# A change to a kernel

A Trainium2 kernel in raw Bass. Each change is traced through the code before it is run; then its result is given, and at the end why.

## The inputs

From the reference program:

~~~python
kernel_name = 'mk_cond_resid_d4_seqx_r4_c012d0'
~~~

The reference program's inputs, by name, type and shape:

~~~text
x: float32 [64, 64, 512]
itok_B_0_15: int32 [64]
itok_B_0_6: int32 [64]
itok_Bx257_0_4111: int32 [64, 257]
itok_B_37_3939: int32 [64]
itok_B_0_7: int32 [64]
fside_8xS_0: float32 [8, 64]
L0_cond_W: float32 [16, 512, 512]
L0_cond_b: float32 [16, 512]
L1_cond_W: float32 [512, 512]
L1_cond_A: float32 [8, 16, 512]
L1_cond_Bm: float32 [8, 512, 16]
L1_cond_scalings: float32 [8]
L2_cond_Wq: float32 [512, 512]
L2_cond_Wk: float32 [256, 512]
L2_cond_Wv: float32 [256, 512]
L2_cond_Wo: float32 [512, 512]
L2_cond_q_norm_scale: float32 [64]
L2_cond_k_norm_scale: float32 [64]
L2_cond_k_blocks: float32 [4112, 4, 16, 64]
L2_cond_v_blocks: float32 [4112, 4, 16, 64]
L3_cond_weights: float32 [8, 64, 64]
~~~

## The kernel

This version passes the check below. Parts that the changes do not touch are left out, as marked.

~~~python
import concourse.bass as bass
from concourse import mybir
from contextlib import ExitStack
F32 = mybir.dt.float32
F32R = mybir.dt.float32r
I32 = mybir.dt.int32
ALU = mybir.AluOpType
ACT = mybir.ActivationFunctionType
AX = mybir.AxisListType
NB, T, D = 64, 64, 512
P = 128
DC = D // P
NP = NB // 2
NE, NA, RANK, NS = 16, 8, 16, 8
H, G, HD = 8, 4, 64
GP = G // 2
BLK, NSLOT, NBLK = 16, 257, 4112
WIN = 256
NK = WIN + T
KVD = 2 * G * HD
WSLOT = (WIN + T) // BLK + 1
WHALF = (WSLOT + 1) // 2
NWIN = 254
RUNS = T // BLK + 1
NRUN = NB * RUNS
REAL_COLS = (0, 12, 12 + RUNS * BLK, 12 + RUNS * BLK + NRUN, 13 + RUNS * BLK + NRUN)
REALS = REAL_COLS[4] + 2 * HD
PREP_STEP = NP - 22
MERGE_PARTS = 4
ROW_STEP = NP - 5
EPS = 1e-6
NONE = 60000
BIG = float(2.0 ** 100)
NEGLEN = WIN + WSLOT * BLK
BITS = 9
PAIR = 2
ROWLEN = NK + 2 ** BITS
KV_SLOTS = 8
KV_AHEAD = 2
KV_EARLY = 4
PACE = 3
PV_INCS = 1
WARM, WARM_X, WARM_T, WARM_Q, WARM_KEYS = 9, 6, 6, 24, 26
OWN = P
BANK = 512
# ... lines 46 to 50 left out
def build(nc, a):
    ctx = ExitStack()
    with ctx:
        def sb(name, shape, dt=F32, scope=ctx):
            return scope.enter_context(nc.sbuf_tensor(name, shape, dt))
        def sem(name):
            return ctx.enter_context(nc.semaphore(name))
        old_pairs = a["kvrows"].rearrange("(q r) n -> q (r n)", r=PAIR)
        new_rows = nc.dram_tensor("new_rows", (NB * T, KVD), F32).ap()
        x2_dram = nc.dram_tensor("x2_dram", (NP, P, D), F32).ap()
        q_dram = nc.dram_tensor("q_dram", (NB, P, GP * P), F32).ap()
        writer = nc.dram_tensor("writer", (NBLK, BLK), I32).ap()
        tok_dram = nc.dram_tensor("tok_dram", (NB, RUNS * BLK), F32).ap()
        blk_dram = nc.dram_tensor("blk_dram", (NB, RUNS), F32).ap()
# ... lines 65 to 93 left out
        cnt = sb("cnt", [P, 3])
        wr_idx = sb("wr_idx", [P, 3], I32)
        table_i = sb("table_i", [P, WHALF, BLK], I32)
        win_both = sb("win_both", [P, WHALF], I32)
        rows = [sb(f"rows{i}", [P, ROWLEN]) for i in range(2)]
        shifted = sb("shifted", [P, ROWLEN])
        bits = sb("bits", [P, BITS])
        none_i = sb("none_i", [P, NBLK * BLK // P], I32)
        ring = sb("ring", [P, KV_SLOTS * 3 * KVD])
        w0 = ring[:, 0:4 * DC * D].rearrange("p (s n) -> p s n", s=4)
        xt = ring[:, XT0:ROT0].rearrange("p (s c t) -> p s c t", s=2, c=DC)
        rot_a, rot_b, rot = (ring[:, ROT0 + 12 * HD * i:ROT0 + 12 * HD * (i + 1)].rearrange("p (g d) -> p g d", d=HD) for i in range(3))
        tab = ring[:, TAB0:CS0].rearrange("p (s w f n) -> p s w f n", s=2, w=2, f=4)
        cs = ring[:, CS0:].rearrange("p (s n) -> p s n", s=2)
        kv = ring[:, :].rearrange("p (s c n) -> p s c n", s=KV_SLOTS, c=3)
        x_in = sb("x_in", [P, 2, D])
        bias_in = sb("bias_in", [P, 2, D])
        xb = x_in
        x1 = sb("x1", [P, 2, D])
        xam = sb("xam", [P, 2, P])
        x2 = sb("x2", [P, 2, D])
        sq = sb("sq", [P, 12, HD])
        ss = sb("ss", [P, 2, 12])
        rms = sb("rms", [P, 2, 12])
        q_rot = sb("q_rot", [P, 2, D])
        kv_out = sb("kv_out", [P, 2, KVD])
        q_t = sb("q_t", [P, 2, 2, DC, T])
        stage = sb("stage", [P, DC * (2 * D + KVD)])
        w1_stage = stage[:, 0:DC * D].rearrange("p (c n) -> p c n", c=DC)
        wqkv_stage = stage[:, DC * D:].rearrange("p (c n) -> p c n", c=DC)
        wo_stage = w1_stage
        tok_row = stage[:, 0:NRUN * BLK].rearrange("p (r o) -> p r o", o=BLK)
        with ExitStack() as first:
            w1_hi, w1_lo = (sb(n, [P, DC, D], F32R, first) for n in ("w1_hi", "w1_lo"))
            wqkv_hi, wqkv_lo = (sb(n, [P, DC, D + KVD], F32R, first) for n in ("wqkv_hi", "wqkv_lo"))
            lora_a = sb("lora_a", [P, DC, P], F32, first)
            lora_b = sb("lora_b", [P, D], F32, first)
            x1t = sb("x1t", [P, DC, P], F32, first)
            x1t_hi, x1t_lo, x2t_hi, x2t_lo = (sb(n, [P, DC, P], F32R, first) for n in ("x1t_hi", "x1t_lo", "x2t_hi", "x2t_lo"))
        q_in = sb("q_in", [P, 4, GP, P])
        wo_hi, wo_lo = (sb(n, [P, DC, D], F32R) for n in ("wo_hi", "wo_lo"))
        kt = sb("kt", [P, 2, GP, T + NK])
        big = sb("big", [P, 2 * 2 * G * NK])
        sm = big[:, 0:2 * G * NK].rearrange("p (s g n) -> p s g n", s=2, g=G)
        prob = big[:, 2 * G * NK:].rearrange("p (s n) -> p s n", s=2)
        mask = sb("mask", [P, 2, T + NK])
        neg_max = sb("neg_max", [P, 2, G])
        row_sum = sb("row_sum", [P, 2, G])
        recip = sb("recip", [P, 2, G])
        pt = sb("pt", [P, 2, 2, 2, P])
        pt2 = sb("pt2", [P, 2, P])
        ot_hi, ot_lo = (sb(n, [P, 2, DC, P], F32R) for n in ("ot_hi", "ot_lo"))
        x2_in, x3, x4 = x_in, bias_in, x1
        bd = sb("bd", [P, 2, P])
        sbias = sb("sbias", [P, 2, 1])
        banks = ctx.enter_context(nc.psum_tensor("banks", [P, 8 * BANK], F32))
        ps = [banks[:, BANK * i:BANK * (i + 1)] for i in range(8)]
        ps_l0, ps_t2, ps_t3, ps_t1, ps_q, ps_kv, ps_la, ps_l1 = ps
        ps_s = [banks[:, n:n + NK] for n in S0]
        ps_kt, ps_pt, ps_pt2, ps_x = ps[3], ps[4:6], ps[6][:, 0:GP * P], ps[7]
        ps_o = ps[6][:, GP * P:2 * GP * P]
        ps_last, ps_mix = ps[0:2], ps[2:4]
        ld_ids, ld_small, ld_ident, ld_la, ld_w1, ld_lb, ld_wq, ld_wkv, ld_late, ld_wo = (sem(n) for n in (
            "ld_ids", "ld_small", "ld_ident", "ld_la", "ld_w1", "ld_lb", "ld_wq", "ld_wkv", "ld_late", "ld_wo"))
        cols_i, win_idx_ready, win_loaded = sem("cols_i"), sem("win_idx_ready"), sem("win_loaded")
        dv = sem("dv")
        pool_set, gains_ready = sem("pool_set"), sem("gains_ready")
        runs_stored, runs_loaded, none_stored = sem("runs_stored"), sem("runs_loaded"), sem("none_stored")
        merged_ready, writer_stored, table_loaded = sem("merged_ready"), sem("writer_stored"), sem("table_loaded")
        rows_ready, idx_t, idx_ready = sem("rows_ready"), sem("idx_t"), sem("idx_ready")
        ld_in = [sem(f"ld_in{i}") for i in range(2)]
        ld_xt = [sem(f"ld_xt{i}") for i in range(2)]
        ld_w0 = [sem(f"ld_w0{i}") for i in range(4)]
        ld_first, ld_rope = sem("ld_first"), sem("ld_rope")
        l0_done, t1_done, la_done, h_done = sem("l0_done"), sem("t1_done"), sem("la_done"), sem("h_done")
        t2_done, qkv_done, t3_done = sem("t2_done"), sem("qkv_done"), sem("t3_done")
        x1_ready, xam_ready, x2_ready = sem("x1_ready"), sem("xam_ready"), sem("x2_ready")
        ss_ready, ab_ready = sem("ss_ready"), sem("ab_ready")
        wo_hi_ready, wo_lo_ready, othi_ready = sem("wo_hi_ready"), sem("wo_lo_ready"), sem("othi_ready")
        w_hi_ready, w1_lo_ready, wqkv_lo_ready = sem("w_hi_ready"), sem("w1_lo_ready"), sem("wqkv_lo_ready")
        x1hi_ready, x1lo_ready, x2hi_ready, x2lo_ready = (sem(n) for n in ("x1hi_ready", "x1lo_ready", "x2hi_ready", "x2lo_ready"))
        x1t_ready, qt_ready, sqv_ready = sem("x1t_ready"), sem("qt_ready"), sem("sqv_ready")
        xb_ready, tab_ready, rms_a, rms_ready = sem("xb_ready"), sem("tab_ready"), sem("rms_a"), sem("rms_ready")
        rot_sum, rot_ready = sem("rot_sum"), sem("rot_ready")
        kv_done, sqk_ready, v_ready, k_last, q_last = (sem(n) for n in ("kv_done", "sqk_ready", "v_ready", "k_last", "q_last"))
        st_x2 = [sem(f"st_x2{i}") for i in range(2)]
        st_kv = [sem(f"st_kv{i}") for i in range(2)]
        st_q = [sem(f"st_q{i}") for i in range(2)]
        ld_q = [sem(f"ld_q{i}") for i in range(4)]
        ld_pair = [sem(f"ld_pair{i}") for i in range(2)]
        g_old = [sem(f"g_old{i}") for i in range(KV_SLOTS)]
        g_new = [sem(f"g_new{i}") for i in range(KV_SLOTS)]
        s_shared, s_done, kt_done, pt_done, pv_done = sem("s_shared"), sem("s_done"), sem("kt_done"), sem("pt_done"), sem("pv_done")
        wo_done, l3_done = sem("wo_done"), sem("l3_done")
        ld_mask = sem("ld_mask")
        mask_ready, sm_ready, recip_ready = sem("mask_ready"), sem("sm_ready"), sem("recip_ready")
        pt0_ready, pt1_ready, pt2_ready, ot_ready = sem("pt0_ready"), sem("pt1_ready"), sem("pt2_ready"), sem("ot_ready")
        x3_ready, x4_ready = sem("x3_ready"), sem("x4_ready")
        e_ready, kt_ready, prob_ready = sem("e_ready"), sem("kt_ready"), sem("prob_ready")
        st_out = [sem(f"st_out{i}") for i in range(2)]
        SMALL_DMAS = 2
        IN_DMAS = 5
        TOK_PARTS = 4
        PAIR_DMAS = 5
        def loop(eng, step, slots, first, end, last):
            for n in range(first):
                step(n, n // slots, n % slots)
            with eng.Fori(first // slots, last // slots) as j:
                for s in range(slots):
                    step(j * slots + s, j, s)
            for n in range(last, end):
                step(n, n // slots, n % slots)
        COLUMN_PARTS, WHOLE = ((0, D // 2), (D // 2, D)), ((0, D),)
        def is_last(pair):
            return isinstance(pair, int) and pair == NP - 1
        def on(n, lag, count):
            return not isinstance(n, int) or 0 <= n - lag < count
        def wait(eng, semaphore, value):
            if not isinstance(value, int) or value > 0:
                eng.wait_ge(semaphore, value)
        waits_passed = {"pool": sem("pool_waits_passed"), "dve": sem("dve_waits_passed")}
        def wait_alone(eng, name, semaphore, value):
            wait(eng, semaphore, value)
            if not isinstance(value, int):
                eng.sem_inc(waits_passed[name], 1)
        block = ctx.enter_context(nc.Block())
        @block.sync
        def _(sp):
# ... lines 222 to 312 left out
            def load_queries(b, s):
                wait(sp, s_done, b * G - 3 * G if not isinstance(b, int) or b >= 4 else 0)
                if isinstance(b, int) and b == NB - 2:
                    sp.wait_ge(st_q[1], NP // 2 * 16)
                sp.dma_start(q_in[:, s, :, :].rearrange("p g m -> p (g m)"),
                             q_dram[bass.ds(b, 1)].rearrange("o p n -> (o p) n")).then_inc(ld_q[s], 16)
# ... lines 319 to 321 left out
                if on(b, -2, NB):
                    load_queries(b + 2, (s + 2) % 4)
                if s % 2 == 0 and on(b, 6, NB):
                    k, t = (b // 2 if isinstance(b, int) else j * 2 + s // 2) - 3, 1 - s // 2
                    for i, (n0, n1) in enumerate(COLUMN_PARTS if is_last(k) else WHOLE):
                        sp.wait_ge(x4_ready, k + 1 + i)
                        sp.dma_start(a["out"][bass.ds(k, 1), :, n0:n1].rearrange("o p d -> (o p) d"), x4[:, t, n0:n1]).then_inc(st_out[t], 16)
                if s % 2 == 0 and on(b, 2, NB):
                    k, t = (b // 2 if isinstance(b, int) else j * 2 + s // 2) - 1, 1 - s // 2
                    wait(sp, x4_ready, k - 1)
                    sp.dma_start(x2_in[:, t, :], x2_dram[bass.ds(k, 1)].rearrange("o p d -> (o p) d")).then_inc(ld_pair[t], 16)
                    for h in range(2):
                        u = sp.value_load(ids_sb[0:1, 1, bass.ds(k * 2 + h, 1)], min_val=0, max_val=NS - 1)
                        sp.dma_start(bd[T * h:T * h + T, t, T * h:T * h + T],
                                     a["w3"][bass.ds(u, 1)].rearrange("o c d -> (o c) d")).then_inc(ld_pair[t], 16)
                        sp.dma_start(sbias[T * h:T * h + T, t, :],
                                     a["b3"][bass.ds(u, 1)].rearrange("o d n -> (o d) n")).then_inc(ld_pair[t], 16)
            loop(sp, phase_two, 4, 8, NB + 6, NB - 4)
            for t in range(2):
                sp.wait_ge(st_out[t], (NP // 2 + (len(COLUMN_PARTS) - 1 if t == (NP - 1) % 2 else 0)) * 16)
                sp.wait_ge(st_kv[t], NP // 2 * 16)
            sp.wait_ge(writer_stored, 48)
            sp.wait_ge(none_stored, 16)
        @block.gpsimd
        def _(pool):
            nc.gpsimd.memset(none_i[:, :], NONE).then_inc(pool_set, 1)
            nc.gpsimd.memset(neg_half[:, :], -0.5).then_inc(pool_set, 1)
            pool.wait_ge(win_idx_ready, 1)
            for w in range(2):
                pool.indirect_dma_start(out=win_i[:, w, :], out_offset=None, in_=a["windows"],
                                        in_offset=bass.IndirectOffsetOnAxis(ap=icol[:, 4 + w:5 + w], axis=0)).then_inc(win_loaded, 16)
            def store_writers():
                pool.wait_ge(none_stored, 16)
                pool.wait_ge(merged_ready, 1)
                for m in range(3):
                    n = P if m < 2 else NB
                    pool.indirect_dma_start(out=writer, out_offset=bass.IndirectOffsetOnAxis(ap=wr_idx[0:n, m:m + 1], axis=0),
                                            in_=merged_i[0:n, m, :], in_offset=None,
                                            bounds_check=NBLK - 1, oob_is_err=False).then_inc(writer_stored, 16)
            def load_writers(w0, w1):
                pool.wait_ge(writer_stored, 48)
                pool.wait_ge(cols_i, 1)
                for w in range(w0, min(w1, WHALF)):
                    pool.indirect_dma_start(out=table_i[:, w, :], out_offset=None, in_=writer,
                                            in_offset=bass.IndirectOffsetOnAxis(ap=win_both[:, w:w + 1], axis=0)).then_inc(
                                                table_loaded, 16)
            def sum_x_bias(k, j, s):
                pool.wait_ge(ld_in[s], IN_DMAS * 16 * (j + 1) - (2 * 16 if isinstance(s, int) and s == 0 else 0))
                nc.gpsimd.tensor_tensor(xb[:, s, :], x_in[:, s, :], bias_in[:, s, :], ALU.add).then_inc(xb_ready, 1)
            SIDE = {PREP_STEP + 3 * MERGE_PARTS: store_writers}
            for n in range(3):
                SIDE[PREP_STEP + 3 * MERGE_PARTS + 1 + n] = lambda n=n: load_writers(4 * n, 4 * n + 4)
            def phase_one(k, j, s):
                if on(k, 2, NP):
                    pool.wait_ge(ss_ready, k - 1)
                    nc.gpsimd.tensor_tensor(rms[:, s, :], ss[:, s, :], neg_half[:, :], ALU.pow).then_inc(rms_ready, 1)
                    pool.wait_ge(ab_ready, k - 1)
                    wait(pool, rot_ready, k - 2)
                    nc.gpsimd.tensor_tensor(rot[:, :, :], rot_a[:, :, :], rot_b[:, :, :], ALU.add).then_inc(rot_sum, 1)
                    pool.wait_ge(rot_sum, k - 1)
                    pool.wait_ge(rms_ready, k - 1)
                    wait(pool, t3_done, k - 3)
                    wait(pool, st_kv[s], 16 * (j - 1))
                    nc.gpsimd.tensor_tensor(q_rot[:, s, :].rearrange("p (g d) -> p g d", d=HD), rot[:, 0:8, :],
                                            rms[:, s, 0:8].unsqueeze(2).to_broadcast([P, 8, HD]), ALU.mult)
                    nc.gpsimd.tensor_tensor(kv_out[:, s, 0:256].rearrange("p (g d) -> p g d", d=HD), rot[:, 8:12, :],
                                            rms[:, s, 8:12].unsqueeze(2).to_broadcast([P, 4, HD]), ALU.mult).then_inc(rot_ready, 1)
                if isinstance(k, int) and k == 2:
# ... lines 390 to 392 left out
                if on(k, 0, NP):
                    wait(pool, ab_ready, k - 1)
                    if isinstance(k, int) and k == 0:
                        pool.wait_ge(ld_rope, 2 * 16)
                    nc.gpsimd.tensor_tensor(tab[:, s, :, :, :].rearrange("p w f n -> p w (f n)"),
                                            gains[:, :, :, :].rearrange("p w f n -> p w (f n)"),
                                            cs[:, s, :].unsqueeze(1).to_broadcast([P, 2, P]), ALU.mult).then_inc(tab_ready, 1)
# ... lines 400 to 403 left out
            def gather_old(b):
                s = b % KV_SLOTS
                if b >= KV_SLOTS:
                    pool.wait_ge(pv_done, PV_INCS * (b - KV_SLOTS + 1))
                if s == ROT0 // (3 * KVD) and b < KV_SLOTS:
                    pool.wait_ge(q_last, 1)
                n = b - KV_AHEAD - PACE + 1
                if n >= 0:
                    pool.wait_ge(s_done, G * n + 2)
                pool.indirect_dma_start(out=kv[:, s, 0:PAIR, :].rearrange("p c n -> p (c n)"), out_offset=None, in_=old_pairs,
                                        in_offset=bass.IndirectOffsetOnAxis(ap=idx[:, b, 0:1], axis=0)).then_inc(g_old[s], 16)
            def gather_first():
                pool.wait_ge(idx_ready, 1)
                pool.wait_ge(l0_done, NP)
                for b in range(KV_EARLY):
                    gather_old(b)
            SIDE[NP - 1] = gather_first
            loop(pool, phase_one, 2, 4, NP + 1, PREP_STEP)
            def last_pow(g0, g1, count):
                t = (NP - 1) % 2
                pool.wait_ge(ss_ready, count)
                nc.gpsimd.tensor_tensor(rms[:, t, g0:g1], ss[:, t, g0:g1], neg_half[:, g0:g1], ALU.pow).then_inc(rms_ready, 1)
            last_pow(8, 12, NP)
            pool.wait_ge(h_done, NP)
            pool.wait_ge(qkv_done, NP)
            nc.gpsimd.memset(bd[:, :, :], 0.0).then_inc(pool_set, 1)
            last_pow(0, 8, NP + 1)
            pool.wait_ge(rot_ready, NP - 1)
            pool.wait_ge(tab_ready, NP)
            def gather_new(b):
# ... lines 434 to 437 left out
                if n > 0:
                    pool.wait_ge(pt_done, 3 * n)
                pool.indirect_dma_start(out=kv[0:OWN, s, 2, :], out_offset=None, in_=new_rows,
                                        in_offset=bass.IndirectOffsetOnAxis(ap=idx[0:OWN, b, 3:4], axis=0)).then_inc(g_new[s], 16)
                pool.wait_ge(g_old[s], 16 * (b // KV_SLOTS + 1))
                for c in range(2):
# ... lines 444 to 447 left out
                    if n >= 0 and c == 1:
                        pool.wait_ge(prob_ready, G * n + 2)
                    pool.indirect_dma_start(out=kv[:, s, c, :], out_offset=None, in_=new_rows,
                                            in_offset=bass.IndirectOffsetOnAxis(ap=idx[:, b, 1 + c:2 + c], axis=0),
                                            bounds_check=NB * T - 1, oob_is_err=False).then_inc(g_new[s], 16)
            for s in range(2):
                pool.wait_ge(st_kv[s], NP // 2 * 16)
            gather_new(0)
            for b in range(1, NB):
                gather_new(b)
                if KV_EARLY <= b + KV_AHEAD < NB:
                    gather_old(b + KV_AHEAD)
        @block.tensor
        def _(pe):
            def keep_warm(count):
                for _ in range(count):
                    nc.tensor.transpose(ps_l0[:, 0:P], ident[:, :], ident[:, :])
            def warm_up(count):
                for _ in range(count):
                    nc.tensor.matmul(ps_l1[:, 0:P], none_i[:, 0:P].bitcast(F32), none_i[:, P:2 * P].bitcast(F32), start=True, stop=True)
            def experts(k, j, s):
                pe.wait_ge(ld_xt[s], 16 * (j + 1))
# ... lines 470 to 477 left out
                for c in range(DC):
# ... lines 479 to 481 left out
                    for h in range(2):
                        last = nc.tensor.matmul(ps_l0[T * h:T * h + T, :], xt[:, s, c, T * h:T * h + T],
                                                w0[:, 2 * s + h, c * D:(c + 1) * D], start=(c == 0), stop=(c == DC - 1))
                last.then_inc(l0_done, 1)
                if isinstance(k, int) and k == 0:
                    warm_up(WARM_X)
            def transpose_x2(k, r):
                pe.wait_ge(x2_ready, k)
                wait(pe, x2lo_ready, k - 1)
                for c in range(DC):
                    last = nc.tensor.transpose(ps_t2[:, c * P:(c + 1) * P], x2[:, r, c * P:(c + 1) * P], ident[:, :])
                last.then_inc(t2_done, 1)
            def project_inputs(k):
                if isinstance(k, int) and k == NP:
# ... lines 496 to 498 left out
                    for ps_out, n0, done in ((ps_kv, D, kv_done), (ps_q, 0, qkv_done)):
                        for x_part, w_part in ((x2t_hi, wqkv_hi), (x2t_hi, wqkv_lo), (x2t_lo, wqkv_hi)):
                            if x_part is x2t_lo:
                                pe.wait_ge(x2lo_ready, k)
                            for c in range(DC):
                                last = nc.tensor.matmul(ps_out[:, :], x_part[:, c, :], w_part[:, c, n0:n0 + D],
                                                        start=(c == 0 and x_part is x2t_hi and w_part is wqkv_hi),
                                                        stop=(c == DC - 1 and x_part is x2t_lo))
                        last.then_inc(done, 1)
                elif on(k, 1, NP):
                    pe.wait_ge(x2hi_ready, k)
# ... lines 510 to 513 left out
                    for ps_out, n0 in ((ps_q, 0), (ps_kv, D)):
                        if isinstance(k, int) and k == 1 and n0 == D:
                            pe.wait_ge(w_hi_ready, 3)
                        for c in range(DC):
                            nc.tensor.matmul(ps_out[:, :], x2t_hi[:, c, :], wqkv_hi[:, c, n0:n0 + D], start=(c == 0), stop=False)
                    pe.wait_ge(x2lo_ready, k)
                    if isinstance(k, int) and k == 1:
                        pe.wait_ge(wqkv_lo_ready, 1)
                    for ps_out, n0 in ((ps_q, 0), (ps_kv, D)):
                        if isinstance(k, int) and k == 1 and n0 == D:
                            pe.wait_ge(wqkv_lo_ready, 2)
                        for c in range(DC):
                            nc.tensor.matmul(ps_out[:, :], x2t_lo[:, c, :], wqkv_hi[:, c, n0:n0 + D], start=False, stop=False)
                        for c in range(DC):
                            last = nc.tensor.matmul(ps_out[:, :], x2t_hi[:, c, :], wqkv_lo[:, c, n0:n0 + D], start=False, stop=(c == DC - 1))
                    last.then_inc(qkv_done, 1)
            def transpose_queries(k, s):
                if isinstance(k, int) and k == NP + 1:
                    pe.wait_ge(q_last, 1)
                else:
                    pe.wait_ge(rot_ready, k - 1)
                wait(pe, qt_ready, k - 2)
                for c in range(DC):
                    last = nc.tensor.transpose(ps_t3[:, c * P:(c + 1) * P], q_rot[:, s, c * P:(c + 1) * P], ident[:, :])
                last.then_inc(t3_done, 1)
            def phase_one(k, j, s):
                r = 1 - s
# ... lines 541 to 549 left out
                if isinstance(k, int) and k == NP - 1:
                    pe.wait_ge(rows_ready, 1)
                    pe.wait_ge(xam_ready, NP - 1)
                    for c in range(2):
                        nc.tensor.transpose(ps_la[:, (1 + c) * P:(2 + c) * P], rows[0][:, c:WIN:PAIR], ident[:, :])
                    nc.tensor.transpose(ps_la[:, P + WIN:], rows[0][:, WIN:WIN + P], ident[:, :]).then_inc(idx_t, 1)
                if on(k, 2, NP) and not (isinstance(k, int) and k == NP):
                    transpose_queries(k, s)
                if on(k, 0, NP):
# ... lines 559 to 562 left out
                    for c in range(DC):
                        last = nc.tensor.transpose(ps_t1[:, c * P:(c + 1) * P], x1[:, s, c * P:(c + 1) * P], ident[:, :])
                    last.then_inc(t1_done, 1)
                    if isinstance(k, int) and k == 0:
                        warm_up(WARM_T)
# ... lines 568 to 573 left out
                if on(k, 0, NP):
# ... lines 575 to 580 left out
                    for c in range(DC):
                        last = nc.tensor.matmul(ps_la[:, 0:P], lora_a[:, c, :], x1t[:, c, :], start=(c == 0), stop=(c == DC - 1))
                    last.then_inc(la_done, 1)
                    wait(pe, x2_ready, k)
                    if isinstance(k, int) and k == 0:
# ... lines 586 to 589 left out
                    for x_part, w_part in ((x1t_hi, w1_hi), (x1t_hi, w1_lo), (x1t_lo, w1_hi)):
                        for c in range(DC):
                            nc.tensor.matmul(ps_l1[:, :], x_part[:, c, :], w_part[:, c, :],
                                             start=(c == 0 and x_part is x1t_hi and w_part is w1_hi), stop=False)
                    pe.wait_ge(xam_ready, k + 1)
                    if isinstance(k, int) and k == 0:
                        pe.wait_ge(ld_lb, 16)
                    nc.tensor.matmul(ps_l1[:, :], xam[:, s, :], lora_b[:, :], start=False, stop=True).then_inc(h_done, 1)
            loop(pe, phase_one, 2, 4, NP + 2, NP - 2)
            pe.wait_ge(idx_ready, 1)
# ... lines 600 to 604 left out
            def transpose_keys(b, j, s, p):
                if p == 0:
                    pe.wait_ge(g_old[s], 16 * (j + 1))
                    pe.wait_ge(g_new[s], 48 * (j + 1))
                wait(pe, kt_ready, 2 * b + p)
                for c in range(2):
                    nc.tensor.transpose(ps_kt[:, T + c * P:T + (c + 1) * P], kv[:, s, c, p * P:(p + 1) * P], ident[:, :])
                last = nc.tensor.transpose(own_kt, kv[:, s, 2, p * P:(p + 1) * P], ident[:, :])
                last.then_inc(kt_done, 1)
            keep_warm(WARM_KEYS)
            for p in range(GP):
                transpose_keys(0, 0, 0, p)
            def phase_two(b, j, s):
# ... lines 618 to 621 left out
                def scores():
# ... lines 623 to 625 left out
                    def piece(g, n0, n1):
                        r0, k0 = HD * (g % 2), T * (1 - g % 2)
                        return nc.tensor.matmul(banks[:, S0[g] + n0:S0[g] + n1], q_in[r0:r0 + HD, s % 4, g // 2, :],
                                                kt[r0:r0 + HD, s % 2, g // 2, k0 + n0:k0 + n1], start=True, stop=True)
                    piece(2, BANK - NK, NK).then_inc(s_shared, 1)
                    piece(1, 0, NK).then_inc(s_done, 1)
# ... lines 632 to 636 left out
                def transpose_probs():
                    for p, copied in ((0, pt0_ready), (1, pt1_ready)):
                        pe.wait_ge(prob_ready, G * b - G + 2 * p + 2)
                        wait(pe, copied, b - 1)
                        for q in range(2):
                            for c in range(2):
                                last = nc.tensor.transpose(ps_pt[p][:, (q * 2 + c) * P:(q * 2 + c + 1) * P],
                                                           prob[:, r % 2, (5 * p + 3 * q + c) * P:(5 * p + 3 * q + c + 1) * P], ident[:, :])
                        last.then_inc(pt_done, 1)
                    wait(pe, pt2_ready, b - 1)
                    wait(pe, ot_ready, b - 1)
                    for p in range(GP):
                        last = nc.tensor.transpose(ps_pt2[:, p * P:(p + 1) * P], prob[:, r % 2, (5 * p + 2) * P:(5 * p + 3) * P], ident[:, :])
                    last.then_inc(pt_done, 1)
                def values():
                    pe.wait_ge(pt0_ready, b)
                    pe.wait_ge(pt1_ready, b)
                    pe.wait_ge(pt2_ready, b)
                    wait(pe, ot_ready, b - 1)
                    for p in range(GP):
                        for c in range(2):
                            for q in range(2):
                                v0 = G * HD + (2 * p + q) * HD
                                nc.tensor.matmul(ps_o[HD * q:HD * q + HD, p * P:(p + 1) * P], kv[:, r, c, v0:v0 + HD], pt[:, p, q, c, :],
                                                 start=(c == 0 and p == 0), stop=False, skip_group_check=True)
                    for p in range(GP):
                        for q in range(2):
                            v0 = G * HD + (2 * p + q) * HD
                            last = nc.tensor.matmul(ps_o[HD * q:HD * q + HD, p * P:(p + 1) * P], kv[T * q:T * q + T, r, 2, v0:v0 + HD],
                                                    pt2[T * q:T * q + T, p, :], start=False, stop=(p == GP - 1), skip_group_check=True)
                    last.then_inc(pv_done, 1)
                def project(chunks, out, n0=0, n1=D):
                    for c in chunks:
                        for n, (o_part, w_part) in enumerate(((ot_hi, wo_hi), (ot_hi, wo_lo), (ot_lo, wo_hi))):
                            last = nc.tensor.matmul(out[:, n0:n1], o_part[:, pair_s, c, :], w_part[:, c, n0:n1],
                                                    start=(c == 0 and n == 0), stop=(c == DC - 1 and n == 2))
                    return last
                if on(b, 0, NB):
                    scores()
                behind_probs = isinstance(b, int) and b == NB
                if second_half and not behind_probs and not is_last(pair):
                    project(range(DC // 2, DC), ps_x).then_inc(wo_done, 1)
                if on(b, -1, NB):
                    transpose_keys(b + 1, j + (s == KV_SLOTS - 1), (s + 1) % KV_SLOTS, 0)
                if on(b, 1, NB):
                    transpose_probs()
                if second_half and behind_probs:
                    project(range(DC // 2, DC), ps_x).then_inc(wo_done, 1)
                if on(b, -1, NB):
                    transpose_keys(b + 1, j + (s == KV_SLOTS - 1), (s + 1) % KV_SLOTS, 1)
                if first_half:
                    pe.wait_ge(ot_ready, 2 * pair + 2)
                    if isinstance(b, int) and b == 3:
                        pe.wait_ge(wo_hi_ready, 1)
                        pe.wait_ge(wo_lo_ready, DC)
                    if is_last(pair):
                        for i, (n0, n1) in enumerate(COLUMN_PARTS):
                            project(range(DC), ps_last[i], n0, n1).then_inc(wo_done, 1)
                    else:
                        wait(pe, x4_ready, pair)
# ... lines 697 to 699 left out
                if second_half:
                    pe.wait_ge(ld_pair[pair_s], PAIR_DMAS * 16 * (j * 2 + s // 4))
                    for i, (n0, n1) in enumerate(COLUMN_PARTS if is_last(pair) else WHOLE):
                        pe.wait_ge(x3_ready, pair + 1 + i)
                        nc.tensor.matmul((ps_mix[i] if is_last(pair) else ps_x)[:, n0:n1], bd[:, pair_s, :], x3[:, pair_s, n0:n1],
                                         start=True, stop=True).then_inc(l3_done, 1)
                if on(b, 1, NB) and not behind_probs:
                    values()
            loop(pe, phase_two, KV_SLOTS, KV_SLOTS, NB + 3, NB - KV_SLOTS)
        @block.scalar
        def _(act):
            act.dma_start(numbers[:, :], a["numbers"]).then_inc(ld_small, 16)
            act.dma_start(reals[:, :], a["reals"]).then_inc(ld_small, 16)
            act.wait_ge(ld_w1, 16)
            nc.scalar.activation(w1_hi[:, :, :], w1_stage, ACT.Copy).then_inc(w_hi_ready, 1)
            def copy_queries(k, j, s):
                act.wait_ge(t3_done, k - 1)
                wait(act, st_q[s], 16 * j - 16)
                nc.scalar.activation(q_t[:, s, :, :, :], ps_t3[:, :].rearrange("p (c h t) -> p h c t", c=DC, h=2),
                                     ACT.Copy).then_inc(qt_ready, 1)
            def store_queries(k, s):
                act.wait_ge(qt_ready, k - 1)
                act.dma_start(q_dram[bass.ds(k * 2 - 4, 2)].rearrange("h p n -> p h n"),
                              q_t[:, s, :, :, :].rearrange("p h c t -> p h (c t)")).then_inc(st_q[s], 16)
            def phase_one(k, j, s):
                r = 1 - s
                if on(k, 1, NP):
                    act.wait_ge(t2_done, k)
                    wait(act, qkv_done, k - 1)
                    nc.scalar.activation(x2t_hi[:, :, :].rearrange("p c t -> p (c t)"), ps_t2[:, :], ACT.Copy).then_inc(x2hi_ready, 1)
                if on(k, 2, NP) and not (isinstance(k, int) and k == NP):
                    copy_queries(k, j, s)
                if on(k, 0, NP):
                    act.wait_ge(t1_done, k + 1)
                    wait(act, h_done, k)
                    nc.scalar.activation(x1t_hi[:, :, :].rearrange("p c t -> p (c t)"), ps_t1[:, :], ACT.Copy).then_inc(x1hi_ready, 1)
                    nc.scalar.activation(x1t[:, :, :].rearrange("p c t -> p (c t)"), ps_t1[:, :], ACT.Copy).then_inc(x1t_ready, 1)
                if isinstance(k, int) and k == 0:
                    act.wait_ge(ld_wq, 16)
                    nc.scalar.activation(wqkv_hi[:, :, 0:D], wqkv_stage[:, :, 0:D], ACT.Copy).then_inc(w_hi_ready, 1)
                if isinstance(k, int) and k == 0:
                    act.wait_ge(ld_wkv, 2 * 16)
                    nc.scalar.activation(wqkv_hi[:, :, D:], wqkv_stage[:, :, D:], ACT.Copy).then_inc(w_hi_ready, 1)
                if on(k, 2, NP) and not (isinstance(k, int) and k == NP):
                    store_queries(k, s)
                if isinstance(k, int) and k == NP:
# ... lines 746 to 748 left out
                    act.wait_ge(st_kv[r], 16 * (j - 1 + s))
                    nc.scalar.activation(kv_out[:, r, 256:512], ps_kv[:, 256:512], ACT.Copy).then_inc(v_ready, 1)
                    act.wait_ge(qkv_done, k)
                    nc.scalar.activation(sq[:, 0:8, :].rearrange("p g d -> p (g d)"), ps_q[:, :], ACT.Square).then_inc(sqv_ready, 1)
                    copy_queries(k, j, s)
                    store_queries(k, s)
                elif on(k, 1, NP):
                    act.wait_ge(qkv_done, k)
                    wait(act, ss_ready, k - 1)
                    nc.scalar.activation(sq[:, 0:8, :].rearrange("p g d -> p (g d)"), ps_q[:, :], ACT.Square)
                    nc.scalar.activation(sq[:, 8:12, :].rearrange("p g d -> p (g d)"), ps_kv[:, 0:256], ACT.Square)
                    wait(act, st_kv[r], 16 * (j - 1 + s))
                    nc.scalar.activation(kv_out[:, r, 256:512], ps_kv[:, 256:512], ACT.Copy).then_inc(sqv_ready, 1)
            loop(act, phase_one, 2, 4, NP + 1, NP)
            act.wait_ge(ld_wo, 16)
            act.wait_ge(h_done, NP)
            act.wait_ge(qkv_done, NP)
            nc.scalar.activation(wo_hi[:, :, :], wo_stage, ACT.Copy).then_inc(wo_hi_ready, 1)
            phase_one(NP + 1, (NP + 1) // 2, (NP + 1) % 2)
            def copy_keys(b, s, p):
                act.wait_ge(kt_done, 2 * b + p + 1)
                wait(act, s_done, G * b - G if not isinstance(b, int) or b >= 2 else 0)
                nc.scalar.activation(kt[:, s % 2, p, :], ps_kt[:, 0:T + NK], ACT.Copy).then_inc(kt_ready, 1)
            for p in range(GP):
                copy_keys(0, 0, p)
            def phase_two(b, j, s):
                def exps(g):
                    act.wait_ge(sm_ready, G * b + g + 1)
                    wait(act, pt_done, 3 * b - 3)
                    nc.scalar.activation(prob[:, s % 2, g * NK:(g + 1) * NK], sm[:, s % 2, g, :], ACT.Exp, bias=neg_max[:, s % 2, g:g + 1],
                                         scale=-1.0, accum_out=row_sum[:, s % 2, g:g + 1]).then_inc(e_ready, 1)
                def copy_second():
                    act.wait_ge(pt_done, 3 * b - 1)
                    wait(act, pv_done, b - 1)
                    nc.scalar.activation(pt[:, 1, :, :, :].rearrange("p q c t -> p (q c t)"), ps_pt[1][:, :], ACT.Copy).then_inc(pt1_ready, 1)
                def copy_own():
                    act.wait_ge(pt_done, 3 * b)
                    nc.scalar.activation(pt2[:, :, :].rearrange("p q t -> p (q t)"), ps_pt2[:, 0:GP * P], ACT.Copy).then_inc(pt2_ready, 1)
                keys_lead = s % 2 == 1
                if keys_lead and on(b, -1, NB):
                    copy_keys(b + 1, s + 1, 0)
                if on(b, 0, NB):
                    exps(0)
                    exps(1)
                if not keys_lead and on(b, -1, NB):
                    copy_keys(b + 1, s + 1, 0)
                if on(b, 1, NB):
                    copy_second()
                    copy_own()
                if on(b, 0, NB):
                    exps(2)
                    exps(3)
                if on(b, -1, NB):
                    copy_keys(b + 1, s + 1, 1)
                if on(b, 1, NB):
                    pair = (b - 1) // 2 if isinstance(b, int) else j * 2 + (s - 1) // 2
                    h = (s - 1) % 2
                    act.wait_ge(pv_done, b)
                    wait(act, wo_done, pair - 1)
                    nc.scalar.activation(ot_hi[:, ((s - 1) % 4) // 2, :, T * h:T * h + T],
                                         ps_o[:, 0:2 * P].rearrange("p (c t) -> p c t", c=2 * GP), ACT.Copy).then_inc(othi_ready, 1)
            loop(act, phase_two, 4, 4, NB + 1, NB - 4)
        @block.vector
        def _(dve):
            chain = [0]
            def link(ins):
                chain[0] += 1
                ins.then_inc(dv, 1)
                dve.wait_ge(dv, chain[0])
            V = nc.vector
# ... lines 819 to 852 left out
            def take_tables():
                dve.wait_ge(win_loaded, 32)
                link(V.tensor_copy(win_f[:, :, :], win_i[:, :, :]))
                link(V.tensor_copy(win_both[NB:P, :], win_i[NB:P, 0, 0:WHALF]))
                link(V.tensor_copy(win_both[0:NB, 0:WSLOT - WHALF], win_i[0:NB, 0, WHALF:]))
                link(V.tensor_copy(win_both[0:NB, WSLOT - WHALF:], win_i[0:NB, 0, WSLOT - 1:]))
                V.tensor_copy(scol[:, 5:6], scol[:, 3:4]).then_inc(cols_i, 1)
                for m in range(3):
                    for h in range(2 if m < 2 else 1):
                        link(V.tensor_copy(run_col[T * h:T * h + T, m:m + 1], win_f[T * h:T * h + T, 1, 2 * m + h:2 * m + h + 1]))
            def merge_runs(m, part):
                n = P if m < 2 else NB
                if part == 0:
                    dve.wait_ge(runs_loaded, (1 + TOK_PARTS) * 16)
                    count_later(m, n)
                for o in range(BLK * part // MERGE_PARTS, BLK * (part + 1) // MERGE_PARTS):
                    link(V.tensor_tensor_reduce(later[0:n, :], same[0:n, m, :], tok_row[0:n, :, o], 1.0, 0.0, ALU.mult, ALU.max,
                                                accum_out=merged[0:n, m, o:o + 1]))
                if part == MERGE_PARTS - 1:
                    name_writers(m, n)
            def count_later(m, n):
                link(V.tensor_scalar(same[0:n, m, :], blk_row[0:n, :], run_col[0:n, m:m + 1], None, ALU.is_equal))
                link(V.scalar_tensor_tensor(later[0:n, :], run_row[0:n, :], fcols[0:n, R0 + m:R0 + m + 1], same[0:n, m, :],
                                            ALU.is_gt, ALU.mult, accum_out=cnt[0:n, m:m + 1]))
            def name_writers(m, n):
                link(V.scalar_tensor_tensor(wr_idx[0:n, m:m + 1], cnt[0:n, m:m + 1], 8192.0, run_col[0:n, m:m + 1], ALU.mult, ALU.add))
                link(V.tensor_scalar(merged2[0:n, m, :], merged[0:n, m, :], 0.0, NONE + 1.0, ALU.is_equal, ALU.mult))
                link(V.scalar_tensor_tensor(merged_i[0:n, m, :], merged[0:n, m, :], -1.0, merged2[0:n, m, :], ALU.add, ALU.add))
                if m == 2:
                    V.tensor_copy(scol[:, 6:7], scol[:, 3:4]).then_inc(merged_ready, 1)
            def make_rows():
                link(V.memset(rows[0][:, NEGLEN:], 0.0))
                link(V.tensor_scalar(win_f[:, 0, :], win_f[:, 0, :], float(BLK), None, ALU.mult))
                link(V.tensor_tensor(rows[0][0:NB, WIN:NEGLEN].rearrange("p (w o) -> p w o", o=BLK),
                                     win_f[0:NB, 0, :].unsqueeze(2).to_broadcast([NB, WSLOT, BLK]),
                                     mrow[0:NB, 0:BLK].unsqueeze(1).to_broadcast([NB, WSLOT, BLK]), ALU.add))
                dve.wait_ge(table_loaded, 16 * WHALF)
                link(V.tensor_copy(rows[0][NB:P, WIN:WIN + WHALF * BLK], table_i[NB:P, :, :].rearrange("p w o -> p (w o)")))
                link(V.tensor_copy(rows[0][NB:P, WIN + WHALF * BLK:NEGLEN],
                                   table_i[0:NB, 0:WSLOT - WHALF, :].rearrange("p w o -> p (w o)")))
                link(V.tensor_copy(rows[0][:, 0:WIN], rows[0][:, WIN:WIN + 1].to_broadcast([P, WIN])))
            def shift_rows(part):
                for i in range(3 * part, min(3 * part + 3, BITS - 1)):
                    n = BITS - 1 - i
                    size = NK + 2 ** n - 1
                    src, dst = rows[i % 2], rows[(i + 1) % 2]
                    link(V.tensor_tensor(shifted[:, 0:size], src[:, 2 ** n:2 ** n + size], src[:, 0:size], ALU.subtract))
                    link(V.scalar_tensor_tensor(dst[:, 0:size], shifted[:, 0:size], bits[:, n:n + 1], src[:, 0:size], ALU.mult, ALU.add))
                if part == 2:
                    link(V.tensor_tensor(shifted[:, 0:T], rows[0][:, WIN - 1:NK - 1], rows[0][:, WIN:NK], ALU.subtract))
                    link(V.scalar_tensor_tensor(rows[0][:, NK:NK + T], shifted[:, 0:T], bits[:, 0:1], rows[0][:, WIN:NK], ALU.mult, ALU.add))
                    V.tensor_copy(rows[0][:, WIN:NK], rows[0][:, NK:NK + T]).then_inc(rows_ready, 1)
            def take_indices():
                dve.wait_ge(idx_t, 1)
                tview = ps_la[:, P:].rearrange("p (c w b) -> p c w b", c=3, w=2)
                V.tensor_scalar(idx[:, :, 0], tview[:, 0, 0, :], 1.0 / PAIR, None, ALU.mult)
                for c in range(PAIR):
                    V.tensor_copy(idx[:, :, 1 + c], tview[:, c, 1, :])
                V.tensor_copy(idx[:, :, 3], tview[:, 2, 1, :]).then_inc(idx_ready, 1)
# ... lines 912 to 936 left out
            SIDE = {2: take_tables, ROW_STEP: make_rows, NP - 1: take_indices}
# ... lines 938 to 942 left out
            def add_x1(k, s):
                dve.wait_ge(l0_done, k + 1)
                dve.wait_ge(xb_ready, k + 1)
                wait(dve, t1_done, k - 1)
                wait(dve, x2_ready, k - 1)
                V.tensor_tensor(x1[:, s, :], ps_l0[:, :], xb[:, s, :], ALU.add).then_inc(x1_ready, 1)
            def split_x2(k):
                dve.wait_ge(x2hi_ready, k)
                V.tensor_tensor(x2t_lo[:, :, :].rearrange("p c t -> p (c t)"), ps_t2[:, :],
                                x2t_hi[:, :, :].rearrange("p c t -> p (c t)").bitcast(F32), ALU.subtract).then_inc(x2lo_ready, 1)
            def split_inputs(i):
                dve.wait_ge(w_hi_ready, 2 + i)
                V.tensor_tensor(wqkv_lo[:, :, D * i:D * i + D], wqkv_stage[:, :, D * i:D * i + D],
                                wqkv_hi[:, :, D * i:D * i + D].bitcast(F32), ALU.subtract).then_inc(wqkv_lo_ready, 1)
            def phase_one(k, j, s):
# ... lines 958 to 982 left out
                elif on(k, 1, NP):
# ... lines 984 to 990 left out
                    for w, src, g0, n in ((0, ps_q, 0, 8), (1, ps_kv, 8, 4)):
# ... lines 992 to 995 left out
                        V.tensor_tensor(rot_b[:, g0:g0 + n, 0:32], u[:, :, 32:64], t[:, 2, :].unsqueeze(1).to_broadcast([P, n, 32]), ALU.mult)
                        last = V.tensor_tensor(rot_b[:, g0:g0 + n, 32:64], u[:, :, 0:32], t[:, 3, :].unsqueeze(1).to_broadcast([P, n, 32]),
                                               ALU.mult)
                    last.then_inc(ab_ready, 1)
                if on(k, 0, NP):
                    dve.wait_ge(h_done, k + 1)
# ... lines 1002 to 1005 left out
            def make_mask(b, s):
                wait(dve, sm_ready, G * b - G)
                V.tensor_copy(mask[:, s % 2, NK - 1:NK], beyond[:, bass.ds(b, 1)])
                V.tensor_scalar(mask[:, s % 2, T:NK - 1], iota[:, 0:WIN - 1], first_key[:, bass.ds(b, 1)], BIG,
                                ALU.is_lt, ALU.mult).then_inc(mask_ready, 1)
# ... lines 1011 to 1013 left out
            def phase_two(b, j, s):
                def copy_first():
                    dve.wait_ge(pt_done, 3 * b - 2)
                    wait(dve, pv_done, b - 1)
                    V.tensor_copy(pt[:, 0, :, :, :].rearrange("p q c t -> p (q c t)"), ps_pt[0][:, :]).then_inc(pt0_ready, 1)
                def split_outputs():
                    dve.wait_ge(othi_ready, b)
                    h, t = (s - 1) % 2, ((s - 1) % 4) // 2
                    V.tensor_tensor(ot_lo[:, t, :, T * h:T * h + T], ps_o[:, 0:2 * P].rearrange("p (c t) -> p c t", c=2 * GP),
                                    ot_hi[:, t, :, T * h:T * h + T].bitcast(F32), ALU.subtract).then_inc(ot_ready, 1)
                added, finished = s % 2 == 0 and on(b, 4, NB), s % 2 == 1 and on(b, 5, NB)
                pair, pair_s = (b // 2 if isinstance(b, int) else j * 2 + s // 2) - 2, s // 2
                def masked(g):
                    dve.wait_ge(s_done, G * b + G)
                    wait_alone(dve, "dve", e_ready, G * b + g - 2 * G + 1)
                    k0 = T * (1 - g % 2)
                    V.tensor_tensor_reduce(sm[:, s % 2, g, :], ps_s[g], mask[:, s % 2, k0:k0 + NK], 1.0, 3.0e38,
                                           ALU.add, ALU.min, accum_out=neg_max[:, s % 2, g:g + 1]).then_inc(sm_ready, 1)
                if finished:
                    wait(dve, st_out[pair_s], 16 * (j - 1))
                    for i, (n0, n1) in enumerate(COLUMN_PARTS if is_last(pair) else WHOLE):
                        dve.wait_ge(l3_done, pair + 1 + i)
                        dve.wait_ge(x3_ready, pair + 1 + i)
                        V.scalar_tensor_tensor(x4[:, pair_s, n0:n1], (ps_mix[i] if is_last(pair) else ps_x)[:, n0:n1], sbias[:, pair_s, 0:1],
# ... lines 1038 to 1046 left out
                if added:
                    dve.wait_ge(ld_pair[pair_s], PAIR_DMAS * 16 * j)
                    for i, (n0, n1) in enumerate(COLUMN_PARTS if is_last(pair) else WHOLE):
                        dve.wait_ge(wo_done, pair + 1 + i)
                        V.tensor_tensor(x3[:, pair_s, n0:n1], (ps_last[i] if is_last(pair) else ps_x)[:, n0:n1], x2_in[:, pair_s, n0:n1],
                                        ALU.add).then_inc(x3_ready, 1)
# ... lines 1053 to 1075 left out
def kernel(x, itok_B_0_15, itok_B_0_6, itok_Bx257_0_4111, itok_B_37_3939, itok_B_0_7, fside_8xS_0, L0_cond_W, L0_cond_b,
# ... lines 1077 to 1081 left out
    A = np.ascontiguousarray
# ... lines 1083 to 1087 left out
    windows = np.lib.stride_tricks.sliding_window_view(padded, WSLOT, axis=1)
    wq = np.asarray(L2_cond_Wq).reshape(GP, 2, 2, HD, DC, P).transpose(5, 4, 0, 2, 1, 3)
    wo = np.asarray(L2_cond_Wo).reshape(D, GP, 2, 2, HD).transpose(2, 4, 1, 3, 0)
    kvrows = np.concatenate([np.asarray(t).transpose(0, 2, 1, 3).reshape(NBLK * BLK, G * HD)
# ... lines 1092 to 1123 left out
    arrays.update({
# ... lines 1125 to 1131 left out
        "numbers": A(np.concatenate([np.tile(kvl, 2)[:, None], np.broadcast_to(kvl, (P, NB)),
# ... lines 1133 to 1139 left out
    aps = {n: nc.dram_tensor("in_" + n, v.shape, mybir.dt.from_np(v.dtype), kind="ExternalInput").ap() for n, v in arrays.items()}
    aps["out"] = nc.dram_tensor("out", (NP, P, D), F32, kind="ExternalOutput").ap()
# ... lines 1142 to 1145 left out
~~~

## The check

Each version is built for the chip and then run in the instruction-level simulator with its race detector on. The run must end, and the outputs must be finite and agree with the reference within bounds. A version can fail by a data race, a semaphore race, a deadlock, NaN or inf, wrong values, a read of memory that it has not written, or a refusal by the build. The simulator fills memory that was never written with NaN and refuses most reads of bytes that still belong to an earlier tile.

## Change 1, to the kernel above

~~~diff
--- before.py
+++ after.py
@@ -118,6 +118,7 @@
         q_rot = sb("q_rot", [P, 2, D])
         kv_out = sb("kv_out", [P, 2, KVD])
         q_t = sb("q_t", [P, 2, 2, DC, T])
+        pt2 = sb("pt2", [P, 2, GP, P])
         stage = sb("stage", [P, DC * (2 * D + KVD)])
         w1_stage = stage[:, 0:DC * D].rearrange("p (c n) -> p c n", c=DC)
         wqkv_stage = stage[:, DC * D:].rearrange("p (c n) -> p c n", c=DC)
@@ -141,7 +142,6 @@
         row_sum = sb("row_sum", [P, 2, G])
         recip = sb("recip", [P, 2, G])
         pt = sb("pt", [P, 2, 2, 2, P])
-        pt2 = sb("pt2", [P, 2, P])
         ot_hi, ot_lo = (sb(n, [P, 2, DC, P], F32R) for n in ("ot_hi", "ot_lo"))
         x2_in, x3, x4 = x_in, bias_in, x1
         bd = sb("bd", [P, 2, P])
@@ -184,7 +184,7 @@
         g_old = [sem(f"g_old{i}") for i in range(KV_SLOTS)]
         g_new = [sem(f"g_new{i}") for i in range(KV_SLOTS)]
         s_shared, s_done, kt_done, pt_done, pv_done = sem("s_shared"), sem("s_done"), sem("kt_done"), sem("pt_done"), sem("pv_done")
-        wo_done, l3_done = sem("wo_done"), sem("l3_done")
+        wo_done, l3_done, pt2_set = sem("wo_done"), sem("l3_done"), sem("pt2_set")
         ld_mask = sem("ld_mask")
         mask_ready, sm_ready, recip_ready = sem("mask_ready"), sem("sm_ready"), sem("recip_ready")
         pt0_ready, pt1_ready, pt2_ready, ot_ready = sem("pt0_ready"), sem("pt1_ready"), sem("pt2_ready"), sem("ot_ready")
@@ -346,6 +346,7 @@
         def _(pool):
             nc.gpsimd.memset(none_i[:, :], NONE).then_inc(pool_set, 1)
             nc.gpsimd.memset(neg_half[:, :], -0.5).then_inc(pool_set, 1)
+            nc.gpsimd.memset(pt2[:, :, :, :], 0.0).then_inc(pt2_set, 1)
             pool.wait_ge(win_idx_ready, 1)
             for w in range(2):
                 pool.indirect_dma_start(out=win_i[:, w, :], out_offset=None, in_=a["windows"],
@@ -662,8 +663,8 @@
                     for p in range(GP):
                         for q in range(2):
                             v0 = G * HD + (2 * p + q) * HD
-                            last = nc.tensor.matmul(ps_o[HD * q:HD * q + HD, p * P:(p + 1) * P], kv[T * q:T * q + T, r, 2, v0:v0 + HD],
-                                                    pt2[T * q:T * q + T, p, :], start=False, stop=(p == GP - 1), skip_group_check=True)
+                            last = nc.tensor.matmul(ps_o[HD * q:HD * q + HD, p * P:(p + 1) * P], kv[:, r, 2, v0:v0 + HD],
+                                                    pt2[:, q, p, :], start=False, stop=(p == GP - 1), skip_group_check=True)
                     last.then_inc(pv_done, 1)
                 def project(chunks, out, n0=0, n1=D):
                     for c in chunks:
@@ -782,8 +783,13 @@
                     wait(act, pv_done, b - 1)
                     nc.scalar.activation(pt[:, 1, :, :, :].rearrange("p q c t -> p (q c t)"), ps_pt[1][:, :], ACT.Copy).then_inc(pt1_ready, 1)
                 def copy_own():
+                    if isinstance(b, int) and b == 1:
+                        act.wait_ge(pt2_set, 1)
                     act.wait_ge(pt_done, 3 * b)
-                    nc.scalar.activation(pt2[:, :, :].rearrange("p q t -> p (q t)"), ps_pt2[:, 0:GP * P], ACT.Copy).then_inc(pt2_ready, 1)
+                    for q in range(2):
+                        last = nc.scalar.activation(pt2[T * q:T * q + T, q, :, :].rearrange("p g t -> p (g t)"), ps_pt2[T * q:T * q + T, 0:GP * P],
+                                                    ACT.Copy)
+                    last.then_inc(pt2_ready, 1)
                 keys_lead = s % 2 == 1
                 if keys_lead and on(b, -1, NB):
                     copy_keys(b + 1, s + 1, 0)
~~~

### Trace

**Step 1. Hunks in order.**
- Allocation: `pt2 = sb("pt2", [P, 2, GP, P])` now precedes `stage`, outside the `first` scope. Four dims, 2·2·128·4 = 2048 B per partition.
- The old `pt2` of shape `[P, 2, P]`, 1024 B, is removed after `pt`.
- Semaphore `pt2_set` is added.
- Pool gets a third opening memset, all of `pt2` to 0.0, incrementing `pt2_set`.
- PE `values()`: the own-key matmuls take `kv[:, r, 2, v0:v0 + HD]` and `pt2[:, q, p, :]`, 128 rows where there were 64. The output in bank 6 (`ps_o`) is unchanged.
- ACT `copy_own`: a wait on `pt2_set` at b = 1, then two activations by partition half, the second one incrementing `pt2_ready`.

**Step 2. Placement and space.** Is the early memset harmful to a buffer sharing those bytes? The old `pt2` lay in space reused from `first`, where x1t lives during phase one. The new one is allocated under `ctx` before `first` opens, so no phase-one tensor shares it. The persistent part grows 2048 B and the later part shrinks 1024 B. Lines 65 to 93 are left out, so the total cannot be formed. Peak growth in phase two is 1 KiB and in phase one 2 KiB, small in both.

**Step 3. Shifted aliases.** Taking offsets from the start of `first`:
- `first`: w1 0–16384, wqkv to 49152, lora_a to 51200, lora_b to 53248, x1t to 55296, x1t_hi to 57344, x1t_lo to 59392, x2t_hi to 61440, x2t_lo to 63488.
- Later buffers: q_in to 4096, wo to 20480, kt to 26624, big to 47104, mask to 50176, three small ones to 50272, pt to 54368. These are unmoved relative to `first`.
- ot_hi moves to 54368–58464, ot_lo to 58464–62560, bd to 62560–63584, sbias to 63584–63592.

Before, bd began at 63584, past `first`. Now it covers part of x2t_lo. Can its memset hit live data? Pool runs `pool.wait_ge(h_done, NP)` and `pool.wait_ge(qkv_done, NP)` before `memset(bd...)`. In `project_inputs(NP)` the loop does `ps_kv` first and `ps_q` with `qkv_done` last, so the NP-th increment follows the last read of x2t_lo. DVE's write of x2t_lo is upstream of that read through `x2lo_ready`. The new overlap is covered.

The DMAs into bd need the memset before them. The `pool_set` count they could use is still three increments, because the new memset uses its own semaphore. The waiting line itself is left out. sbias remains beyond 63488.

ot_hi now reaches into x1t. ACT writes ot_hi only after `pv_done`, and ACT has already waited for `h_done` at NP, which follows the lora matmuls that read x1t. ot_lo is written after `othi_ready`, downstream of the same chain.

**Step 4. Who writes each byte of `pt2` before PE reads it?** The q = 0 matmul reads `pt2[:, 0, p, :]`: partitions 0–63 come from ACT, and 64–127 from the memset. The q = 1 matmul reads the mirror image. Is the memset ordered before the ACT write and the PE read? `loop(act, phase_two, 4, 4, NB + 1, NB - 4)` unrolls n = 0..3 as ints, so b = 1 is an int and `act.wait_ge(pt2_set, 1)` runs before the first copy. Phase b = 0 never calls `copy_own` (`on(b, 1, NB)` is false). PE waits `pt2_ready` ≥ b, so at b = 1 it follows ACT, which followed Pool. Later trips, b = 30 or b = 64, rewrite only the ACT halves, and the zeros stay.

**Step 5. Two activations, one increment.** Does `pt2_ready` cover the q = 0 copy? The Trainium skill's PSUM page says the ScalarE queue is strict FIFO and that an engine-attached increment fires on completion of its instruction. The q = 0 copy is ahead of the incrementing one on that queue. The count stays one per b: b = 1 gives 1, b = 64 gives 64, agreeing with `pe.wait_ge(pt2_ready, b)` and `wait(pe, pt2_ready, b - 1)`.

**Step 6. Overwrite of `pt2` and bank 6.** For b = 2, could ACT write `pt2` while values(1) reads it? `copy_second` just before waits `pv_done` ≥ 1, and `pt_done` ≥ 6 follows values(1) in PE order. Ordered.

In bank 6, the split copy reads partitions 0–63, then 64–127. PE writes that bank next in `values()`, after `pt2_ready` ≥ b. DVE's read of `ps_o` for the previous batch ended before `wait(pe, ot_ready, b - 1)` let the third transpose group run, and ACT waits for that group through `pt_done` ≥ 3b. No two engines meet in the bank.

**Step 7. Mathematics.** Chunk 5p+2 of `prob` covers columns 640p+256 to 640p+383: group 2p columns 256–319 land on partitions 0–63, and group 2p+1 columns 0–63 on 64–127. `piece` uses k0 = 64 for even groups and 0 for odd ones, so those are the own keys in both. The copies keep q = 0 on partitions 0–63 and q = 1 on 64–127, and both sides use column order (p, t). Each matmul adds the old 64 products plus 64 products with zero.

Could 0 × something be NaN? The extra factors are `kv` slot-2 rows on the other half. `gather_new` writes `kv[0:OWN, s, 2, :]` with OWN = 128, all 512 columns and without a bounds check, from `new_rows`. Pool waits for both `st_kv` semaphores before those gathers. Both halves were already needed, one for each q. The operands are finite, so the zeros contribute nothing. PE waits `g_new` ≥ 48(j+1) in `transpose_keys`, which covers the gather in full.

**Step 8. Legality.** lhsT is [128, 64] and rhs [128, 128], both fp32 in SBUF, starting at partition 0. Output is 64 partitions from 0 or 64, 128 columns in one bank. The `start` flags did not change, so the `has_written` handling is unaltered: the first value matmul of each q clears the bank in its quadrants, and the own-key ones add. Activation shapes are [64, 256] on both sides, starting at 0 or 64. The Pool memset is on SBUF. ACT reading PSUM is allowed.

**Step 9. Hang or semaphore limits.** The `pt2_set` increment sits before any Pool wait, so ACT's new wait cannot block for ever. It has one increment and one waiter. Counting the declared semaphores gives about 124, below the 256 on the core, of which some are reserved.

**Step 10. Weighing.** No fault has been found. The riskiest new accesses are PE's read of the zero halves, closed by `act.wait_ge(pt2_set, 1)` followed by `pt2_ready`, and bd over x2t_lo, closed by `pool.wait_ge(qkv_done, NP)`. What remains is the space total, which depends on omitted allocations. The forecast is that this version passes.

Verdict before the run: it passes the check (chance of passing: 90 in 100).

### Result

The version passed the check. It also gave the right result on a Trainium2 chip.

## Why change 1 passed

A near version read memory that it had not written, or went out of bounds:

~~~text
RuntimeError: Attempt to read data for sbuf tensor pt2 (id: 75) accessed memory that's potentially conflicting with
  - x1t (line 55, 
~~~

From that version to this one:

~~~diff
--- before.py
+++ after.py
@@ -119,4 +119,5 @@
         kv_out = sb("kv_out", [P, 2, KVD])
         q_t = sb("q_t", [P, 2, 2, DC, T])
+        pt2 = sb("pt2", [P, 2, GP, P])
         stage = sb("stage", [P, DC * (2 * D + KVD)])
         w1_stage = stage[:, 0:DC * D].rearrange("p (c n) -> p c n", c=DC)
@@ -142,5 +143,4 @@
         recip = sb("recip", [P, 2, G])
         pt = sb("pt", [P, 2, 2, 2, P])
-        pt2 = sb("pt2", [P, 2, GP, P])
         ot_hi, ot_lo = (sb(n, [P, 2, DC, P], F32R) for n in ("ot_hi", "ot_lo"))
         x2_in, x3, x4 = x_in, bias_in, x1
~~~

The matmul over `pt2[:, q, p, :]` reads all 128 partitions, but `copy_own` writes only partitions `T * q:T * q + T` of each q. The other half must hold the zeros of the single `memset(pt2[:, :, :, :], 0.0)` at the start of Pool's program, from then until the last batch.

That holds because `pt2` is now allocated under `ctx` before `with ExitStack() as first:`. No tensor of `first` can take its bytes. The near version differs only in the placement: `pt2` came after `pt`, in space freed by `first`. By the printed sizes, counted from the start of `first` and without padding, that is 54368 to 56416, while `x1t` lies at 53248 to 55296. The early zeros and phase one's `x1t` then share bytes, and the untouched halves are no longer `pt2`'s data when PE reads them. The message names this pair: a read of `pt2` "potentially conflicting with" `x1t`. The old 64-row form was safe in that space, since `copy_own` rewrote every byte that was read.

Order is kept by `act.wait_ge(pt2_set, 1)` at b = 1 and then by `pt2_ready`. The rule on another tensor's bytes comes from the check's text and the message; the lifetimes come from the code. The chip run of this version was right; the near version on a chip is not run.

The trace in hindsight. The forecast was right. Step 2 decided it, with step 4: the new `pt2` is under `ctx` before `first` opens, and the zero halves are written once and ordered by `pt2_set`. Step 3 recounts correctly: `x1t` 53248 to 55296, `x2t_lo` to 63488, `bd` 62560 to 63584. The semaphore total of 124 also recounts.

The result settles the space total left open in step 2 and, for this run, the new overlap of `bd` with `x2t_lo`. Step 7 rested partly on the left-out `own_kt` and on left-out lines of `gather_new`; the `pool_set` wait in step 3 is left out too.

To carry over. When a kernel starts to rely on bytes zeroed once at the start, check that the buffer shares no space with a scope that is live between that memset and the last read. Check this even where the old, fully rewritten buffer was safe there.
